# A change to a kernel

A Trainium2 kernel in raw Bass. Each change is traced through the code before it is run; then its result is given, and at the end why.

## The inputs

From the reference program:

~~~python
kernel_name = 'mk_macaron_d2_jaxref_r8_a1fea6'
~~~

The reference program's inputs, by name, type and shape:

~~~text
L0_attn_x: float32 [2, 1024, 128]
L0_attn_Wq: float32 [128, 128]
L0_attn_bq: float32 [128]
L0_attn_Wk: float32 [128, 128]
L0_attn_bk: float32 [128]
L0_attn_Wv: float32 [128, 1024]
L0_attn_bv: float32 [1024]
L0_attn_gamma: float32 [128]
L0_attn_beta: float32 [128]
L0_ffn_W_r: float32 [128, 128]
L0_ffn_W_k: float32 [128, 128]
L0_ffn_W_v: float32 [128, 128]
L0_ffn_mu_r: float32 [128]
L0_ffn_mu_k: float32 [128]
L1_attn_Wq: float32 [128, 128]
L1_attn_Wk: float32 [128, 128]
L1_attn_Wv: float32 [128, 128]
L1_attn_Wbeta: float32 [8, 128]
L1_attn_bbeta: float32 [8]
L1_attn_Walpha: float32 [8, 128]
L1_attn_balpha: float32 [8]
L1_attn_Wo: float32 [128, 128]
L1_attn_bo: float32 [128]
L1_ffn_Wr: float32 [128, 16]
L1_ffn_br: float32 [16]
L1_ffn_W1: float32 [16, 128, 128]
L1_ffn_b1: float32 [16, 128]
L1_ffn_g1: float32 [16, 128]
L1_ffn_be1: float32 [16, 128]
L1_ffn_W2: float32 [16, 128, 128]
L1_ffn_b2: float32 [16, 128]
~~~

## The kernel

This version passes the check below. Parts that the changes do not touch are left out, as marked.

~~~python
from contextlib import ExitStack
import concourse.bass as bass
from concourse import mybir
F32 = mybir.dt.float32
BF16 = mybir.dt.bfloat16
I32 = mybir.dt.int32
ACT = mybir.ActivationFunctionType
ALU = mybir.AluOpType
AX = mybir.AxisListType
P = 128
B, S = 2, 1024
NT = B * S // P
TB = NT // B
# ... lines 14 to 40 left out
def build(nc, A):
    with ExitStack() as ctx:
# ... lines 43 to 48 left out
        xt = sb("xt", [P, B, PAD + S])
# ... lines 50 to 71 left out
        ps = ctx.enter_context(nc.psum_tensor("ps", [P, 8, 512], F32))
        scratch = nc.dram_tensor("att_parts", [B, 2, NH, 3, DK, S], BF16, kind="Internal").ap()
        n_rows = (2 * S // P + NE - 1) * P
        b1_rows = nc.dram_tensor("b1_rows", [NE, P], F32, kind="Internal").ap()
        rows_in = [nc.dram_tensor(f"rows_in{b}", [n_rows, P], F32, kind="Internal").ap() for b in range(B)]
        rows_out = [nc.dram_tensor(f"rows_out{b}", [n_rows, P], F32, kind="Internal").ap() for b in range(B)]
# ... lines 78 to 115 left out
        s_x = [sem(f"x_loaded{half}") for half in range(B)]
# ... lines 117 to 131 left out
        class Steps:
# ... lines 133 to 140 left out
            def advance(self, chain):
                if chain.last:
                    self.eng.wait_ge(self.s, chain.last)
                chain.last = next(chain.steps, None)
                return chain.last is None
            def finish(self, chain):
                while not self.advance(chain):
                    pass
            def finish_both(self, one, other):
                ended = [False, False]
                while not all(ended):
                    for i, chain in enumerate((one, other)):
                        ended[i] = ended[i] or self.advance(chain)
        class Chain:
            def __init__(self, steps):
                self.steps, self.last = steps, 0
        def keep_clock(pe, bank, n):
            for _ in range(n):
                pe.matmul(ps[:, bank, :], zerob[:, 0:P], zerob[:, :], start=True, stop=True)
        def bc(ap, shape):
            return ap.to_broadcast(shape)
        class Norm:
            stat = sem("norm_stats")
            var, root = sem("norm_variance"), sem("norm_root")
            xl_v, xl_a = sem("norm_xl_by_vector"), sem("norm_xl_by_scalar")
            tp = sem("norm_turned")
            xt_v, xt_a = sem("norm_xt_second_half"), sem("norm_xt_first_half")
            def __init__(self, stats, applied=(0, 0), turned=(0, 0), banks=((6, 7), (6, 7)), lag=1):
                self.lag = lag
                self.stats, self.applied, self.turned, self.banks = stats, applied, turned, banks
# ... lines 171 to 175 left out
        def rsqrt(vs, out, v, n, at=12, ti=0):
# ... lines 177 to 185 left out
        STATS_DONE, VARIANCE_DONE, ROOT_DONE = 20, 7, 8
        def norm_pool_root(pool, n, half):
            k = ROOTS.index((n, half))
            pool.wait_ge(Norm.var, k + 1)
            r = rstd[:, TB * half:TB * (half + 1)]
            nc.gpsimd.tensor_tensor(r, small[:, 6, 0:TB], nhalf[:, :], ALU.pow).then_inc(Norm.root, 1)
        def norm_vector_stats(dve, vs, n, half, double, apply=True):
            lo, hi = TB * half, TB * (half + 1)
            for t in range(lo, hi):
                ins = nc.vector.bn_stats(stat[:, t, :], x[:, t, :])
                if t % 2 and t < hi - 1:
                    yield 0
            yield vs.mark(ins)
            me, mo = stat[:, lo:hi, 1], stat[:, lo:hi, 4]
            ve, vo = stat[:, lo:hi, 2], stat[:, lo:hi, 5]
            d, d2, v, v2 = (small[:, i, 0:TB] for i in (4, 5, 6, 7))
            scale, eps = (1.0 + EPS, EPS * EPS / (1.0 + EPS)) if double else (1.0, EPS)
            nc.vector.tensor_tensor(d, me, mo, ALU.subtract)
            nc.vector.scalar_tensor_tensor(out=v2, in0=ve, scalar=P * eps, in1=vo, op0=ALU.add, op1=ALU.add)
            yield vs.mark(nc.vector.tensor_tensor(mean[:, lo:hi], me, mo, ALU.add))
            nc.vector.tensor_scalar(mean[:, lo:hi], mean[:, lo:hi], 0.5, None, ALU.mult)
            yield vs.mark(nc.vector.scalar_tensor_tensor(out=d2, in0=d, scalar=0.25 * scale, in1=d, op0=ALU.mult, op1=ALU.mult))
            r = rstd[:, lo:hi]
            made = nc.vector.scalar_tensor_tensor(out=v, in0=v2, scalar=scale / P, in1=d2, op0=ALU.mult, op1=ALU.add)
            if (n, half) in ROOTS:
                made.then_inc(Norm.var, 1)
                for _ in range(n.lag):
                    yield 0
                dve.wait_ge(Norm.root, ROOTS.index((n, half)) + 1)
            else:
                yield vs.mark(made)
                yield from rsqrt(vs, r, v, TB)
            nc.vector.scalar_tensor_tensor(out=nmr[:, lo:hi], in0=mean[:, lo:hi], scalar=-1.0, in1=r,
                                           op0=ALU.mult, op1=ALU.mult).then_inc(n.stat, 1)
            if not apply:
                return
            for t in range(lo, hi, 2):
                ins = nc.vector.tensor_scalar(xl[:, t, :], x[:, t, :], mean[:, t:t + 1], rstd[:, t:t + 1],
                                              ALU.subtract, ALU.mult)
                if t < hi - 2:
                    yield 0
            ins.then_inc(n.xl_v, 1)
# ... lines 228 to 233 left out
        def norm_tensor(pe, n, half, groups=(0, 1)):
            pe.wait_ge(n.xl_v, n.applied[half] + 1)
            pe.wait_ge(n.xl_a, n.applied[half] + 1)
            for g in groups:
                if n.turned[half]:
                    pe.wait_ge(n.xt_a if g == 0 else n.xt_v, n.turned[half])
                for j in range(4):
                    ins = pe.transpose(ps[:, n.banks[half][g], j * P:(j + 1) * P], xl[:, TB * half + 4 * g + j, :], cc("ident"))
                ins.then_inc(n.tp, 1)
# ... lines 243 to 262 left out
        def norm_scalar_xt(act, n, half, permuted=False, affine=False):
# ... lines 264 to 269 left out
            ins.then_inc(n.xt_a, 1)
        def norm_scalar_xt_second(act, n, half):
            act.wait_ge(n.tp, 2 * n.turned[half] + 2)
            nc.scalar.activation(xt_out(half, 1, False), norm_xt_in(n, half, 1, False), ACT.Copy).then_inc(n.xt_v, 1)
        def norm_vector_xt(dve, n, half, permuted=False, affine=False):
            dve.wait_ge(n.tp, 2 * n.turned[half] + 2)
            if affine:
                ins = nc.vector.tensor_scalar(xt_out(half, 1, permuted), norm_xt_in(n, half, 1, permuted), wc("gamma"),
                                              wc("beta"), ALU.mult, ALU.add)
            else:
                ins = nc.vector.tensor_copy(xt_out(half, 1, permuted), norm_xt_in(n, half, 1, permuted))
            ins.then_inc(n.xt_v, 1)
        class Ffn:
            mixed = sem("f_mixed")
            k, r, v = sem("f_k"), sem("f_r"), sem("f_v")
            relu, ka, rs = sem("f_relu"), sem("f_relu_squared"), sem("f_gate")
            done, added = sem("f_gated"), sem("f_x_added")
            def __init__(self, before, places, k_banks, r_banks, v_banks):
                self.before = before
                self.banks = {"k": k_banks, "r": r_banks, "v": v_banks}
                self.mix0 = 2 * before
                self.xd, self.xr, self.xk = ([arena_f(places[b][i], S) for b in range(B)] for i in range(3))
                self.relu_, self.ka_, self.gate_, self.t_ = (
                    [arena_f(places[q // 2][i] + 512 * (q % 2), 512) for q in range(2 * B)] for i in range(3, 7))
            def bank(self, name, q):
# ... lines 295 to 310 stand in the diff
        def mix_in(half, g, back):
            return xt[:, half, PAD - back + 512 * g:PAD - back + 512 * (g + 1)]
        def ffn_tensor_k(pe, f, half, quads=(0, 1)):
            for q in (2 * half + g for g in quads):
                pe.wait_ge(f.mixed, f.mix0 + 4 * half + 1 + q % 2)
                if half and f.same("k", q, "k", q - 2):
                    pe.wait_ge(f.relu, f.before + q - 1)
                at = 512 * (q % 2)
                pe.matmul(f.bank("k", q), wc("ffn_k"), f.xk[half][:, at:at + 512], start=True, stop=True).then_inc(f.k, 1)
        def ffn_tensor_r(pe, f, half, quads=(0, 1), js=(0, 1, 2, 3)):
            for q in (2 * half + g for g in quads):
                pe.wait_ge(f.mixed, f.mix0 + 4 * half + 3 + q % 2)
                if f.same("r", q, "k", q):
                    pe.wait_ge(f.relu, f.before + q + 1)
                elif half and f.same("r", q, "r", q - 2):
                    pe.wait_ge(f.rs, f.before + q - 1)
                for j in js:
                    at = 512 * (q % 2) + j * P
                    ins = pe.matmul(f.bank("r", q)[:, j * P:(j + 1) * P], f.xr[half][:, at:at + P], wc("ffn_r"),
                                    start=True, stop=True)
                if 3 in js:
                    ins.then_inc(f.r, 1)
        def ffn_tensor_v(pe, f, half, quads=(0, 1), js=(0, 1, 2, 3)):
            for q in (2 * half + g for g in quads):
                pe.wait_ge(f.ka, f.before + q + 1)
                if f.same("v", q, "r", q):
                    pe.wait_ge(f.rs, f.before + q + 1)
                elif half and f.same("v", q, "v", q - 2):
                    pe.wait_ge(f.done, f.before + q - 1)
                for j in js:
                    ins = pe.matmul(f.bank("v", q)[:, j * P:(j + 1) * P], f.ka_[q][:, j * P:(j + 1) * P], wc("ffn_v"),
                                    start=True, stop=True)
                if 3 in js:
                    ins.then_inc(f.v, 1)
        def ffn_scalar_k(act, f, half, quads=(0, 1)):
            for q in (2 * half + g for g in quads):
                act.wait_ge(f.k, f.before + q + 1)
                nc.scalar.activation(f.relu_[q], f.bank("k", q), ACT.Relu).then_inc(f.relu, 1)
                act.wait_ge(f.relu, f.before + q + 1)
                nc.scalar.activation(f.ka_[q], f.relu_[q], ACT.Square).then_inc(f.ka, 1)
        def ffn_scalar_r(act, f, half, quads=(0, 1)):
            for q in (2 * half + g for g in quads):
                act.wait_ge(f.r, f.before + q + 1)
                nc.scalar.activation(f.gate_[q], f.bank("r", q), ACT.Tanh, scale=0.5).then_inc(f.rs, 1)
        def ffn_vector_add(dve, vs, f, half, quads=(0, 1)):
            for q in (2 * half + i for i in quads):
                dve.wait_ge(f.rs, f.before + q + 1)
                dve.wait_ge(f.v, f.before + q + 1)
                nc.vector.scalar_tensor_tensor(out=f.t_[q], in0=f.gate_[q], scalar=1.0, in1=f.bank("v", q), op0=ALU.add,
                                               op1=ALU.mult).then_inc(f.done, 1)
                dve.wait_ge(f.done, f.before + q + 1)
                xq = x[:, 4 * q:4 * q + 4, :]
                nc.vector.scalar_tensor_tensor(
                    out=xq, in0=f.t_[q].rearrange("p (a b) -> p a b", a=4), scalar=0.25, in1=xq,
                    op0=ALU.mult, op1=ALU.add).then_inc(f.added, 1)
                dve.wait_ge(f.added, f.before + q + 1)
        NQ = 4
        a_qs = arena_b(0, B, NH, S)
        a_ks = arena_b(8192, B, NH, S)
# ... lines 370 to 389 left out
        class a:
# ... lines 391 to 393 left out
            stored = [sem(f"a_parts_stored{i}") for i in range(2 * B)]
# ... lines 395 to 404 left out
            done = sem("a_out_normalised")
        HEADS = [(b, h) for b in range(B) for h in range(NH)]
# ... lines 407 to 445 left out
        def att_tensor_project(pe, n, half):
            pe.wait_ge(n.xt_a, n.turned[half] + 1)
            pe.wait_ge(n.xt_v, n.turned[half] + 1)
            for i in range(2):
                att_tensor_qk(pe, half, i)
            att_tensor_v(pe, half)
        V_BANKS = (6, 2)
        def att_tensor_qk(pe, half, i, groups=(0, 1)):
            if half:
                pe.wait_ge(n1.xt_a, n1.turned[1] + 1)
                pe.wait_ge(n1.xt_v, n1.turned[1] + 1)
                if i:
                    pe.wait_ge(a.f32, 1)
            for g in groups:
                ins = pe.matmul(ps[:, (0 if half else 2 * i) + g, :], wc(("att_q", "att_k")[i]),
                                xt[:, half, PAD + 512 * g:PAD + 512 * (g + 1)], start=True, stop=True)
            if 1 in groups:
                ins.then_inc(a.raw, 1)
        def att_tensor_v(pe, half, ts=tuple(range(TB))):
            pe.wait_ge(s_wvs, 2)
            if half:
                pe.wait_ge(a.sel, NSEL)
            for t in ts:
                ins = pe.matmul(ps[:, V_BANKS[half] + t // 4, (t % 4) * P:(t % 4 + 1) * P],
                                xt[:, half, PAD + t * P:PAD + (t + 1) * P], wvs[:, :], start=True, stop=True)
            if TB - 1 in ts:
                ins.then_inc(a.vps, 1)
# ... lines 473 to 480 left out
        def att_tensor_select(pe, i):
            h, first, parts, at, _ = select_of(i)
# ... lines 483 to 518 left out
        def att_vector_rest(dve, half, i):
            u = 2 * half + i
            dve.wait_ge(a.p1, u + 1)
            if half:
                nc.vector.tensor_tensor(a_f1[i], a_f1[i], part_of(1, 3 * i), ALU.subtract).then_inc(a.r1, 1)
            else:
                nc.vector.scalar_tensor_tensor(out=two_banks(a_r[i]), in0=ps[:, 2 * i:2 * i + 2, :], scalar=att_bias(i),
                                               in1=two_banks(part_of(0, 3 * i)), op0=ALU.add, op1=ALU.subtract)\
                    .then_inc(a.r1, 1)
        def att_vector_part3(dve, half, i):
            u = 2 * half + i
            dve.wait_ge(a.r1, u + 1)
            dve.wait_ge(a.p2, u + 1)
            nc.vector.tensor_tensor(part_of(half, 3 * i + 2), a_f1[i] if half else a_r[i], part_of(half, 3 * i + 1),
                                    ALU.subtract).then_inc(a.p3, 1)
# ... lines 534 to 563 left out
        def att_tensor_row(pe, h):
# ... lines 565 to 567 left out
            elif h == 2:
                pe.wait_ge(a.v, 2)
            elif h == 3:
# ... lines 571 to 574 left out
        def att_scalar_row(act, h):
            act.wait_ge(a.rowp, h + 1)
            nc.scalar.activation(a_qs[96:99, 0, h, 0:512], ps[96:99, ROW_BANKS[h], :], ACT.Copy).then_inc(a.rowc, 1)
        def negmax_of(o):
            return a_nm[:, o % 2, :].rearrange("p (h j) -> p h j", h=NQ)
        def att_vector_negmax(dve, vs):
            dve.wait_ge(a.mpu, last_mp[0] + 1)
            nm, r1 = negmax_of(0), a_nmr[:, :, :]
            parts = a_nmb[:, 0, :].rearrange("p (h i j) -> p i h j", h=NQ, i=3)
            vs.step(nc.vector.tensor_copy(parts[:, 0, :], nm))
            vs.step(nc.vector.tensor_tensor(r1, nm, parts[:, 0, :], ALU.subtract))
            vs.step(nc.vector.tensor_copy(parts[:, 1, :], r1))
            nc.vector.tensor_tensor(parts[:, 2, :], r1, parts[:, 1, :], ALU.subtract).then_inc(a.nm, 1)
        LAST_TURNS = {NO - 2: 4, NO - 1: VALUE_BANK}
        def att_tensor(pe, between, ahead, summed):
            class done:
                ring = 0
            def ring_units(upto):
                while done.ring < upto:
                    u = done.ring
                    ahead(pe, 2 * u)
                    ahead(pe, 2 * u + 1)
                    kind, o, k = ring[u]
                    b, h0, half = octet(o)
                    bank = PAIRS[u % 2]
                    if kind == "mp":
                        if o == 0 and k % 4 == 0:
                            pe.wait_ge(a.sel, 3 * (k // 4 + 1))
                        if o == 0 and k == 1:
                            pe.wait_ge(a.v, 1)
                        if k == 0 and o in STACKED:
                            pe.wait_ge(a.stack[o // 2], 16 * STACKED[o])
                        if u == RING_FIRST - 4:
                            pe.wait_ge(a.f32, 2)
                        if RING_FIRST - 4 <= u < RING_FIRST - 1:
                            keep_clock(pe, ROW_BANKS[0], 2)
                        if u >= 2:
                            pe.wait_ge(a.mpu, u - 1)
                        h, j = h0 + k // 4, 4 * half + k % 4
                        for keys in range(2):
                            ins = pe.matmul(ps[:, bank + keys, :], a_qs[0:96, b, h, j * P:(j + 1) * P],
                                            a_ks[0:96, b, h, keys * 512:(keys + 1) * 512], start=True, stop=True)
                        ins.then_inc(a.mp, 1)
                    elif kind == "turn":
                        pe.wait_ge(a.nm, o + 1)
                        pe.wait_ge(a.mpu, u - 1)
                        pe.transpose(ps[0:48, bank, 0:64].bitcast(BF16), a_nmb[:, o % 2, :], identb[:, :])\
                            .then_inc(a.mp, 1)
                    elif kind == "row":
                        pe.wait_ge(a.nm, o + 1)
                        pe.wait_ge(a.mpu, u - 1)
                        for h in range(2):
                            for j in range(4):
                                ins = pe.matmul(ps[96:99, bank + h, j * P:(j + 1) * P], negmax_parts(1)[:, 2 * k + h, :, j],
                                                identb[:, :], start=True, stop=True)
                        ins.then_inc(a.mp, 1)
# ... lines 631 to 634 left out
                    done.ring += 1
# ... lines 636 to 640 left out
            def scores(n):
# ... lines 642 to 646 left out
                elif o == 1:
                    if n == 32:
                        pe.wait_ge(a.mpu, row_at[1] + 1)
                elif n % 32 == 0:
# ... lines 651 to 653 left out
                elif n >= 3:
# ... lines 655 to 674 left out
            keep_clock(pe, ROW_BANKS[0], 4)
# ... lines 676 to 691 left out
            keep_clock(pe, FILL_BANK, 12)
            summed(pe)
            turn_out(NO - 1)
        def att_vector(dve, vs, between, in_last_octet, copied):
            class done:
                ring = 0
            def ring_units(upto):
                while done.ring < upto:
                    u = done.ring
# ... lines 701 to 710 left out
                    elif kind == "turn":
# ... lines 712 to 715 left out
                    elif kind == "row":
# ... lines 717 to 723 left out
                    done.ring += 1
# ... lines 725 to 738 left out
            def out_add(o):
                dve.wait_ge(a.otp, o - NO + 3)
                out_scaled(o, LAST_TURNS[o]).then_inc(a.done, 1)
                dve.wait_ge(a.done, o - NO + 3)
# ... lines 743 to 768 left out
        def att_pool_negmax(pool, gs, octets):
            for o in octets:
# ... lines 771 to 773 left out
                elif o == 3:
                    pool.wait_ge(a.mp, row_at[1] + 1)
                elif o >= 4:
# ... lines 777 to 808 left out
        r_e = [route_f(1388 + 32 * b, 4, TB) for b in range(B)]
        r_slot = [route_f(1452 + 16 * b, 2 * TB).bitcast(I32) for b in range(B)]
        r_tab = [route_f(1484 + 32 * b, 32).bitcast(I32) for b in range(B)]
        r_sel = [route_f(1548 + 64 * b, 2, 32) for b in range(B)]
        r_slotf = route_f(1676, 2 * TB)
        r_end = arena_f(19520, 32, NE)
        r_gt = route_f(0, B, P)
        t_xg = arena_f(0, B, NGR, 4, P)
        t_y = arena_f(8192, 4, 4, P)
        t_yg = arena_f(10240, B, 2, TB, P)
# ... lines 819 to 827 left out
        class Moe:
# ... lines 829 to 834 left out
            rows_sent = [sem(f"e_rows_sent{b}") for b in range(B)]
            added = sem("e_x_added")
            def __init__(self, i, b, n, banks):
# ... lines 838 to 840 left out
                self.all_sent = 16 * 2 * TB * (i // B + 1)
# ... lines 842 to 951 left out
        def moe_pool_send(pool, m, ahead_of={}):
# ... lines 953 to 956 left out
            pool.wait_ge(s_clean, 32 * B)
# ... lines 958 to 998 left out
        def moe_tensor(pe, pair, between):
# ... lines 1000 to 1010 left out
            def hidden(u):
# ... lines 1012 to 1015 left out
                regs = [pe.alloc_register(f"e{u}_{j}") for j in range(4)]
# ... lines 1017 to 1035 left out
            def out(u):
# ... lines 1037 to 1042 left out
                elif u >= u0 + 1 and u != last - 2:
# ... lines 1044 to 1058 left out
            keep_clock(pe, HIDDEN_BANKS[3], 2)
# ... lines 1060 to 1067 left out
            keep_clock(pe, HIDDEN_BANKS[3], 6)
# ... lines 1069 to 1087 left out
        def moe_tensor_b2(pe, pair):
# ... lines 1089 to 1093 left out
            pe.wait_ge(Moe.gwc, pair[1].i // B + 1)
# ... lines 1095 to 1098 left out
        def moe_vector_b2(dve, vs, pair):
# ... lines 1100 to 1105 left out
            turn = pair[1].i // B + 1
            dve.wait_ge(Moe.gwt, turn)
            nc.vector.tensor_copy(r_gt[:, :, :], ps[:, TURN_IN_BANKS[0], 0:B * P].rearrange("p (b t) -> p b t", b=B)).then_inc(Moe.gwc, 1)
# ... lines 1109 to 1174 left out
        def moe_vector_tiles(dve, vs, pair, slots, behind):
# ... lines 1176 to 1203 left out
            for u in range(u0 - 1, last + 1, 2):
# ... lines 1205 to 1208 left out
                if u < u0:
                    vs.finish_both(slots, Chain(rstds(groups[0], groups[-1])))
                else:
                    vs.finish(Chain(rstds(groups[0], groups[-1])))
# ... lines 1213 to 1215 left out
        def moe_vector_add(dve, vs, m, quarters=range(4)):
# ... lines 1217 to 1257 left out
        class l:
# ... lines 1259 to 1272 left out
            done, y = sem("l_projected"), sem("l_x_added")
# ... lines 1274 to 1306 left out
        class LinTensor:
            def __init__(self, pe, b, m):
                self.pe, self.b, self.m = pe, b, m
            def bank(self, kind, i):
# ... lines 1311 to 1317 left out
                elif self.b:
# ... lines 1319 to 1396 left out
            def project(self, half):
# ... lines 1398 to 1404 left out
                ins.then_inc(l.done, 1)
# ... lines 1406 to 1508 left out
        def lin_scalar(act):
            for b in range(B):
# ... lines 1511 to 1522 left out
        class LinVector:
# ... lines 1524 to 1624 left out
            def add(self, half):
                g = 2 * self.b + half
                self.dve.wait_ge(l.done, g + 1)
                xq = x[:, 4 * g:4 * g + 4, :]
                nc.vector.tensor_tensor(xq, xq, ps[:, 4 + g % 2, :].rearrange("p (a b) -> p a b", a=4), ALU.add).then_inc(l.y, 1)
        def lin_vector(dve, vs, m, n, after, m5):
# ... lines 1631 to 1641 left out
            vs.finish(Chain(l0.states()))
# ... lines 1643 to 1645 left out
            norms = Chain(norm_vector_stats(dve, vs, n, 1, False, False))
            for _ in range(6):
                vs.advance(norms)
            l0.mask(2)
            vs.advance(norms)
            l0.mask(3)
            vs.finish(norms)
# ... lines 1653 to 1671 left out
            norms = Chain(norm_vector_stats(dve, vs, after, 0, False))
            for _ in range(4):
                vs.advance(norms)
            vs.finish_both(Chain(l1.states()), norms)
            l1.mask(0)
            l1.mask(1)
            vs.finish(Chain(moe_vector_gap(dve, vs, m5[0])))
            l1.mask(2)
            l1.mask(3)
            vs.finish(Chain(moe_vector_slots(dve, vs, m5[0])))
            l1.mask(4)
            l1.out_in(0)
            l1.mask(5)
            l1.mask(6)
            l1.add(0)
            l1.mask(7)
            l1.out_in(1)
            dve.wait_ge(l.y, 3)
            norms = Chain(norm_vector_stats(dve, vs, after, 1, False))
            for _ in range(2):
                vs.advance(norms)
            l1.add(1)
            dve.wait_ge(l.y, 4)
            for _ in range(ROOT_DONE - 2):
                vs.advance(norms)
            vs.finish(Chain(moe_vector_gap(dve, vs, m5[1])))
            vs.finish(norms)
            slots = Chain(moe_vector_slots(dve, vs, m5[1]))
            for _ in range(SLOT_DONE):
                vs.advance(slots)
# ... lines 1702 to 1708 stand in the diff
        n4 = Norm((8, 9))
        n5 = Norm((10, 11), (8, 9))
        ROOTS = [(n0, 0), (n0, 1), (n1, 0), (n1, 1), (n2, 0), (n3, 0), (n2, 1), (n4, 0), (n4, 1), (n5, 0), (n5, 1)]
        m3 = [Moe(b, b, n3, ((4, 1), (6, 7))[b]) for b in range(B)]
        m5 = [Moe(2 + b, b, n5, (6, 7)) for b in range(B)]
        block = ctx.enter_context(nc.Block())
        @block.sync
        def _(sp):
            for g in range(4):
                sp.dma_start(x[:, 4 * g:4 * g + 4, :],
                             A["x"].rearrange("(t p) d -> p t d", p=P)[:, 4 * g:4 * g + 4, :]).then_inc(s_x[g // 2], 16)
            sp.dma_start(w[:, :], A["wpack"]).then_inc(s_w, 16)
            sp.dma_start(cst[:, :], A["consts"][:, 0:CTOTAL]).then_inc(s_w, 16)
            sp.dma_start(row[:, :], A["rows"].to_broadcast([P, RTOTAL])).then_inc(s_w, 16)
            sp.dma_start(arena_f(28672, NH * P), A["wv"]).then_inc(s_wv, 16)
            sp.dma_start(b1[:, :], A["b1"]).then_inc(s_mix, 16)
            sp.dma_start(b1r[:, :], A["w1"][:, 0, :]).then_inc(s_w10, 16)
            sp.wait_ge(s_set, 4)
            att_sync_ones(sp, 0)
            for i in range(2):
                att_sync_store(sp, 0, i)
            att_sync_back(sp, 0, 0, 0, 512)
            for i in range(2):
                att_sync_back(sp, 0, i, 1)
            sp.wait_ge(n1.stat, n1.stats[1] + 1)
# ... lines 1734 to 1741 left out
            for b in range(B):
# ... lines 1743 to 1765 left out
            for q in range(8):
                sp.wait_ge(Moe.added, 4 * B + q + 1)
# ... lines 1768 to 1792 left out
        def _(pool):
# ... lines 1794 to 1799 left out
            norm_pool_root(pool, n0, 0)
# ... lines 1801 to 1806 left out
            norm_pool_root(pool, n0, 1)
# ... lines 1808 to 1812 left out
            steps = Steps(pool, s_p)
            norm_pool_root(pool, n1, 0)
            norm_pool_root(pool, n1, 1)
            pool.wait_ge(a.v, 2)
            lin_pool_swap(pool)
            out_bias_parts(steps)
            pool.wait_ge(s_set, 9)
            bias_rows(pool, steps)
            att_pool_negmax(pool, steps, range(1, 6))
            norm_pool_root(pool, n2, 0)
            att_pool_negmax(pool, steps, range(6, 7))
            add_bias(pool)
            att_pool_negmax(pool, steps, range(7, NO))
            norm_pool_root(pool, n3, 0)
            norm_pool_root(pool, n2, 1)
            moe_pool_send(pool, m3[0])
            moe_pool_send(pool, m3[1])
            moe_pool_fetch(pool, m3[0])
            moe_pool_fetch(pool, m3[1], {6: lambda: norm_pool_root(pool, n4, 0)})
            norm_pool_root(pool, n4, 1)
            norm_pool_root(pool, n5, 0)
            moe_pool_send(pool, m5[0], {13: lambda: norm_pool_root(pool, n5, 1)})
            moe_pool_send(pool, m5[1])
            moe_pool_fetch(pool, m5[0])
            moe_pool_fetch(pool, m5[1])
# ... lines 1838 to 1852 stand in the diff
                pe.wait_ge(a.mpu, len(ring))
            if n in (215, 217):
                norm_tensor(pe, n2, 0, ((n - 215) // 2,))
            if n in (223, 225):
                ffn_tensor_k(pe, f2, 0, ((n - 223) // 2,))
            if 229 <= n < 233:
                ffn_tensor_r(pe, f2, 0, ((n - 229) // 2,), HALVES[(n + 1) % 2])
            if 236 <= n < 240:
                ffn_tensor_v(pe, f2, 0, ((n - 236) // 2,), HALVES[n % 2])
            if n in (248, 250):
                raw_tensor(pe, 0, 0, lambda g: pe.wait_ge(f2.added, 2 * B + g + 1), ((n - 248) // 2,))
            if 252 <= n < 256:
                pe.wait_ge(a.done, 1)
                moe_tensor_logits(pe, m3[0], ((n - 252) // 2,), HALVES[n % 2])
        def scalar_in_attention(act, p):
            if p in (38, 46):
                att_scalar_part2(act, 1, (p - 38) // 8)
            if p == 198:
                norm_scalar_apply(act, n2, 0)
            if p == 218:
                norm_scalar_xt(act, n2, 0)
            if p in (226, 228):
                ffn_scalar_k(act, f2, 0, ((p - 226) // 2,))
            if p in (233, 235):
                ffn_scalar_r(act, f2, 0, ((p - 233) // 2,))
            if p in (250, 252):
# ... lines 1879 to 1889 stand in the diff
                if u in (38, 42):
                    att_vector_rest(dve, 1, (u - 38) // 4)
                if u in (46, 50):
                    att_vector_part3(dve, 1, (u - 46) // 4)
                if first <= u:
                    vs.advance(stats)
                if u == len(ring) - 1:
                    vs.finish(stats)
            return between
        def vector_in_last_octet(dve, vs, add):
            norm_vector_xt(dve, n2, 0)
            ffn_vector_mix(dve, vs, n2, f2, 0)
            centre_experts(dve, vs)
            add()
            ffn_vector_add(dve, vs, f2, 0)
            vs.finish(Chain(norm_vector_stats(dve, vs, n3, 0, False)))
            vs.finish(Chain(moe_vector_gap(dve, vs, m3[0])))
        def centre_experts(dve, vs):
            dve.wait_ge(s_b1row, 16)
            mw = small[:, 20, 0:NE]
            vs.step(nc.vector.tensor_reduce(mw, w1[:, :, :], AX.X, ALU.add))
            vs.step(nc.vector.tensor_scalar(mw, mw, 1.0 / P, None, ALU.mult))
            nc.vector.tensor_tensor(w1[:, :, :], w1[:, :, :], bc(mw.unsqueeze(2), [P, NE, P]), ALU.subtract).then_inc(s_w1, 1)
        @block.vector
        def _(dve):
            vs = Steps(dve, s_v)
            dve.wait_ge(s_x[0], 32)
            vs.finish(Chain(norm_vector_stats(dve, vs, n0, 0, False)))
            dve.wait_ge(s_x[1], 32)
            norms = Chain(norm_vector_stats(dve, vs, n0, 1, False))
            for _ in range(7):
                vs.advance(norms)
            dve.wait_ge(s_set, 3)
            dve.wait_ge(s_w, 48)
            norm_vector_xt(dve, n0, 0)
            vs.advance(norms)
            ffn_vector_mix(dve, vs, n0, f0, 0)
            lin_vector_centre(dve)
            vs.finish(norms)
            dve.wait_ge(s_wv, 16)
            nc.vector.tensor_reduce(wvs[:, :], arena_f(28672, P, 8), AX.X, ALU.add).then_inc(s_wvs, 1)
# ... lines 1931 to 1963 stand in the diff
                vs.advance(norms)
            for _ in range(SLOT_DONE - 5):
                vs.advance(slots)
            vs.finish(norms)
            ffn_vector_mix(dve, vs, n2, f2, 1)
            vs.finish(slots)
            ffn_vector_add(dve, vs, f2, 1, (0,))
            norms = Chain(norm_vector_stats(dve, vs, n3, 1, False))
            for _ in range(2):
                vs.advance(norms)
            ffn_vector_add(dve, vs, f2, 1, (1,))
            for _ in range(STATS_DONE - 2):
                vs.advance(norms)
            vs.finish(Chain(moe_vector_gap(dve, vs, m3[1])))
            vs.finish(norms)
            slots = Chain(moe_vector_slots(dve, vs, m3[1]))
            for _ in range(SLOT_DONE):
                vs.advance(slots)
            def behind_m3():
                moe_vector_b2(dve, vs, m3)
                moe_vector_b2_add(dve, vs, m3[0])
                moe_vector_add(dve, vs, m3[0])
                norms = Chain(norm_vector_stats(dve, vs, n4, 0, False, False))
                for _ in range(VARIANCE_DONE):
                    vs.advance(norms)
                moe_vector_b2_add(dve, vs, m3[1])
                vs.finish(norms)
            moe_vector_tiles(dve, vs, m3, slots, behind_m3)
            slots = lin_vector(dve, vs, m3, n4, n5, m5)
            def behind_m5():
                moe_vector_b2(dve, vs, m5)
                for m in m5:
                    moe_vector_b2_add(dve, vs, m)
                moe_vector_add(dve, vs, m5[0])
            moe_vector_tiles(dve, vs, m5, slots, behind_m5)
            moe_vector_add(dve, vs, m5[1])
        @block.scalar
        def _(act):
            norm_scalar_apply(act, n0, 0)
            act.wait_ge(s_w, 48)
            norm_scalar_xt(act, n0, 0)
            ffn_scalar_k(act, f0, 0)
# ... lines 2006 to 2018 stand in the diff
            norm_scalar_apply(act, n1, 1)
            for i in range(3, 6):
                att_scalar_select(act, i)
            norm_scalar_xt(act, n1, 1, permuted=True, affine=True)
            for i in range(6, 9):
                att_scalar_select(act, i)
            att_scalar_f32(act, 0)
            for i in range(9, NSEL):
                att_scalar_select(act, i)
            att_scalar_f32(act, 1)
            att_scalar(act, scalar_in_attention)
            act.wait_ge(a.stored[3], 48)
            moe_scalar_gate(act, m3[0])
            norm_scalar_apply(act, n2, 1)
            norm_scalar_xt(act, n2, 1)
            norm_scalar_xt_second(act, n2, 1)
            ffn_scalar_k(act, f2, 1)
            ffn_scalar_r(act, f2, 1)
            raw_scalar(act, 1, 1)
            norm_scalar_apply(act, n3, 1)
            moe_scalar_scales(act, m3[0])
            moe_scalar_gate(act, m3[1])
            moe_scalar(act, m3, lambda: moe_scalar_scales(act, m3[1]))
            lin_scalar(act)
            raw_scalar(act, 2, 0)
            norm_scalar_apply(act, n5, 0)
            moe_scalar_gate(act, m5[0])
            moe_scalar_scales(act, m5[0])
            raw_scalar(act, 3, 1)
            norm_scalar_apply(act, n5, 1)
            moe_scalar_gate(act, m5[1])
            moe_scalar(act, m5, lambda: moe_scalar_scales(act, m5[1]))
        @block.tensor
        def _(pe):
            pe.wait_ge(s_set, 2)
            keep_clock(pe, 0, CLOCK_FILL)
            pe.wait_ge(s_w, 48)
            pe.wait_ge(s_set, 3)
            norm_tensor(pe, n0, 0)
            lin_tensor_sums(pe)
            keep_clock(pe, 0, 3)
            ffn_tensor_k(pe, f0, 0)
            ffn_tensor_r(pe, f0, 0)
# ... lines 2062 to 2077 stand in the diff
            att_tensor(pe, tensor_in_attention, tensor_in_first_octet, lambda pe: moe_tensor_count(pe, m3[0]))
            keep_clock(pe, FILL_BANK, 24)
            norm_tensor(pe, n2, 1)
            keep_clock(pe, FILL_BANK, 6)
            ffn_tensor_k(pe, f2, 1)
            for q in range(2):
                ffn_tensor_r(pe, f2, 1, (q,))
                ffn_tensor_v(pe, f2, 1, (q,))
                if q == 0:
                    moe_tensor_turn_bases(pe, m3[0])
            raw_tensor(pe, 1, 1, lambda g: pe.wait_ge(f2.added, 2 * B + g + 3), (0,))
            keep_clock(pe, FILL_BANK, 1)
            raw_tensor(pe, 1, 1, lambda g: pe.wait_ge(f2.added, 2 * B + g + 3), (1,))
            moe_tensor_logits(pe, m3[1])
            moe_tensor_scales(pe, m3[0])
            keep_clock(pe, FILL_BANK, 10)
            moe_tensor_count(pe, m3[1])
            keep_clock(pe, FILL_BANK, 9)
            def between_m3(k):
                if k == 0:
                    moe_tensor_turn_bases(pe, m3[1])
                else:
                    moe_tensor_scales(pe, m3[1])
            moe_tensor(pe, m3, between_m3)
            moe_tensor_b2(pe, m3)
            pe.wait_ge(t.yc, 2 * NGR)
            def turned_before(g):
                pe.wait_ge(l.y, 2)
                pe.wait_ge(l.dqtc, 2 * B - 1 + g)
# ... lines 2107 to 2120 left out
            def behind_last_chunk(g):
# ... lines 2122 to 2126 left out
                else:
                    keep_clock(pe, 0, 2)
            lin_tensor(pe, m3, routing_m5, behind_last_chunk)
            keep_clock(pe, FILL_BANK, 18)
            moe_tensor_count(pe, m5[1])
            keep_clock(pe, FILL_BANK, 9)
# ... lines 2133 to 2148 left out
    half = DK // 2
# ... lines 2150 to 2162 left out
def kernel(**inputs):
# ... lines 2164 to 2176 left out
    arrays = {
        "x": g["L0_attn_x"].reshape(B * S, P), "wpack": _np.ascontiguousarray(wpack), "consts": shape_constants(_np),
# ... lines 2179 to 2182 left out
    A["out"] = nc.dram_tensor("out_x", (B * S, P), F32, kind="ExternalOutput").ap()
    build(nc, A)
    r = _run(nc, [{f"in_{k}": v for k, v in arrays.items()}], core_ids=[0])
    return r.results[0]["out_x"].reshape(B, S, P)
~~~

## The check

Each version is built for the chip and then run in the instruction-level simulator with its race detector on. The run must end, and the outputs must be finite and agree with the reference within bounds. A version can fail by a data race, a semaphore race, a deadlock, NaN or inf, wrong values, a read of memory that it has not written, or a refusal by the build. The simulator fills memory that was never written with NaN and refuses most reads of bytes that still belong to an earlier tile.

## Change 1, to the kernel above

~~~diff
--- before.py
+++ after.py
@@ -295,16 +295,16 @@
                 return ps[:, self.banks[name][q], :]
             def same(self, one, q, other, r):
                 return r >= 0 and self.banks[one][q] == self.banks[other][r]
-        def ffn_vector_mix(dve, vs, n, f, half):
+        def ffn_vector_mix(dve, vs, n, f, half, k_parts=(0, 1), r_parts=(0, 1)):
             dve.wait_ge(n.xt_a, n.turned[half] + 1)
-            for g in range(2):
+            for g in k_parts:
                 if g:
                     dve.wait_ge(n.xt_v, n.turned[half] + 1)
                 at = slice(512 * g, 512 * (g + 1))
                 vs.step(nc.vector.tensor_tensor(f.xd[half][:, at], mix_in(half, g, 0), mix_in(half, g, 1), ALU.subtract))
                 nc.vector.scalar_tensor_tensor(out=f.xk[half][:, at], in0=f.xd[half][:, at], scalar=wc("mu_k"),
                                                in1=mix_in(half, g, 1), op0=ALU.mult, op1=ALU.add).then_inc(f.mixed, 1)
-            for g in range(2):
+            for g in r_parts:
                 at = slice(512 * g, 512 * (g + 1))
                 nc.vector.scalar_tensor_tensor(out=f.xr[half][:, at], in0=f.xd[half][:, at], scalar=wc("mu_r"),
                                                in1=mix_in(half, g, 1), op0=ALU.mult, op1=ALU.add).then_inc(f.mixed, 1)
@@ -1702,7 +1702,7 @@
             return slots
         def places(*starts):
             return [start + S * i for start, n in starts for i in range(n)]
-        n0, f0 = Norm((0, 1), (0, 1), (0, 1)), Ffn(0, [places((20480, 7)), places((4096, 4), (12288, 3))], (0, 1, 0, 1), (2, 3, 2, 3), (4, 5, 4, 5))
+        n0, f0 = Norm((0, 1), (0, 1), (0, 1)), Ffn(0, [places((20480, 7)), places((4096, 4), (12288, 3))], (0, 1, 4, 5), (2, 3, 4, 5), (4, 5, 4, 5))
         n1 = Norm((2, 3), (2, 3), (2, 3), ((6, 7), (0, 1)))
         n2, f2 = Norm((4, 6), (4, 6), (4, 5), lag=3), Ffn(2 * B, [places((0, 4), (8192, 3)), places((20480, 7))], (6, 7, 6, 7), (6, 7, 2, 3), (6, 7, 0, 5))
         n3 = Norm((5, 7), (5, 7))
@@ -1838,15 +1838,15 @@
         def tensor_in_first_octet(pe, u):
             if u < 24 and u % 2 and u % 8 < 7:
                 att_tensor_select(pe, 3 * (u // 8 + 1) + u % 8 // 2)
-            elif u in (4, 6):
+            elif u in (8, 10):
                 pe.wait_ge(a.r1, 1)
-                norm_tensor(pe, n1, 1, ((u - 4) // 2,))
-            elif u in (10, 12):
-                att_tensor_qk(pe, 1, 0, ((u - 10) // 2,))
-            elif u in (20, 22):
-                att_tensor_qk(pe, 1, 1, ((u - 20) // 2,))
-            elif 24 <= u < 28:
-                att_tensor_v(pe, 1, (2 * u - 48, 2 * u - 47))
+                norm_tensor(pe, n1, 1, ((u - 8) // 2,))
+            elif u in (14, 16):
+                att_tensor_qk(pe, 1, 0, ((u - 14) // 2,))
+            elif u in (22, 24):
+                att_tensor_qk(pe, 1, 1, ((u - 22) // 2,))
+            elif 26 <= u < 30:
+                att_tensor_v(pe, 1, (2 * u - 52, 2 * u - 51))
         HALVES = ((0, 1), (2, 3))
         def tensor_in_attention(pe, n):
             if n == 215:
@@ -1879,11 +1879,13 @@
                 raw_scalar(act, 0, 0, ((p - 250) // 2,))
             if p == NSC:
                 norm_scalar_apply(act, n3, 0)
-        def vector_between(vs):
+        def vector_between(vs, second):
             stats = Chain(norm_vector_stats(nc.vector, vs, n2, 0, False))
             first = out_at[3] + 1
             def between(dve, u):
-                if u == 3:
+                if u == 1:
+                    vs.finish(second)
+                if u == 5:
                     norm_vector_xt(dve, n1, 1, permuted=True, affine=True)
                 if u == 16:
                     att_vector_values(dve, 1)
@@ -1931,33 +1933,32 @@
             nc.vector.tensor_reduce(bvs[:, 0:P], rc("bv").rearrange("p (a b) -> p a b", b=8), AX.X, ALU.add)\
                 .then_inc(s_wvs, 1)
             ffn_vector_add(dve, vs, f0, 0)
-            norm_vector_xt(dve, n0, 1)
-            ffn_vector_mix(dve, vs, n0, f0, 1)
-            vs.finish(Chain(norm_vector_stats(dve, vs, n1, 0, True)))
-            ffn_vector_add(dve, vs, f0, 1, (0,))
+            norms = Chain(norm_vector_stats(dve, vs, n1, 0, True))
+            for _ in range(VARIANCE_DONE):
+                vs.advance(norms)
+            ffn_vector_mix(dve, vs, n0, f0, 1, (0,), ())
             dve.wait_ge(s_get, 1)
             nc.vector.tensor_copy(ge[:, :, :], ps[0:NE, 1, 0:2 * P].rearrange("p (a b) -> p a b", a=2)).then_inc(s_ge, 1)
+            vs.finish(norms)
+            ffn_vector_mix(dve, vs, n0, f0, 1, (1,), ())
             norm_vector_xt(dve, n1, 0, permuted=True, affine=True)
-            ffn_vector_add(dve, vs, f0, 1, (1,))
-            norms = Chain(norm_vector_stats(dve, vs, n1, 1, True))
-            for _ in range(7):
-                vs.advance(norms)
-            att_vector_rest(dve, 0, 0)
-            for _ in range(2):
-                vs.advance(norms)
-            att_vector_rest(dve, 0, 1)
-            att_vector_part3(dve, 0, 0)
-            vs.advance(norms)
-            att_vector_part3(dve, 0, 1)
+            ffn_vector_mix(dve, vs, n0, f0, 1, ())
+            for i in range(2):
+                att_vector_rest(dve, 0, i)
+            for i in range(2):
+                att_vector_part3(dve, 0, i)
             dve.wait_ge(s_wvs, 2)
             att_vector_values(dve, 0)
-            vs.finish(norms)
+            ffn_vector_add(dve, vs, f0, 1)
+            norms = Chain(norm_vector_stats(dve, vs, n1, 1, True))
+            for _ in range(VARIANCE_DONE):
+                vs.advance(norms)
             slots = Chain(moe_vector_slots(dve, vs, m3[0]))
             def behind_last_values():
                 dve.wait_ge(s_set, 7)
                 for _ in range(5):
                     vs.advance(slots)
-            att_vector(dve, vs, vector_between(vs), vector_in_last_octet, behind_last_values)
+            att_vector(dve, vs, vector_between(vs, norms), vector_in_last_octet, behind_last_values)
             dve.wait_ge(a.stored[3], 48)
             norms = Chain(norm_vector_stats(dve, vs, n2, 1, False))
             for _ in range(VARIANCE_DONE):
@@ -2006,13 +2007,14 @@
             ffn_scalar_r(act, f0, 0)
             norm_scalar_apply(act, n0, 1)
             norm_scalar_xt(act, n0, 1)
-            ffn_scalar_k(act, f0, 1)
-            ffn_scalar_r(act, f0, 1)
+            norm_scalar_xt_second(act, n0, 1)
             norm_scalar_apply(act, n1, 0)
             norm_scalar_xt(act, n1, 0, permuted=True, affine=True)
+            ffn_scalar_k(act, f0, 1)
             for i in range(2):
                 att_scalar_part1(act, i)
             for i in range(2):
+                ffn_scalar_r(act, f0, 1, (i,))
                 att_scalar_part2(act, 0, i)
             for i in range(3):
                 att_scalar_select(act, i)
@@ -2062,16 +2064,19 @@
             pe.wait_ge(l.centred, 2)
             ffn_tensor_v(pe, f0, 0)
             norm_tensor(pe, n0, 1)
-            ffn_tensor_k(pe, f0, 1)
-            ffn_tensor_r(pe, f0, 1)
-            ffn_tensor_v(pe, f0, 1)
-            pe.wait_ge(f0.relu, 4)
+            pe.wait_ge(f0.relu, 2)
             for i, name in enumerate(("g1", "be1")):
                 ins = pe.transpose(ps[0:NE, 1, i * P:(i + 1) * P], wc(name), cc("ident"))
             ins.then_inc(s_get, 1)
+            keep_clock(pe, 0, 9)
+            ffn_tensor_k(pe, f0, 1, (0,))
+            keep_clock(pe, 0, 4)
             norm_tensor(pe, n1, 0)
+            ffn_tensor_k(pe, f0, 1, (1,))
             pe.wait_ge(s_ge, 1)
             att_tensor_project(pe, n1, 0)
+            ffn_tensor_r(pe, f0, 1)
+            ffn_tensor_v(pe, f0, 1)
             for i in range(3):
                 att_tensor_select(pe, i)
             pe.wait_ge(a.onesv, 2)
~~~

### Trace

1. The diff, in order.
 - `ffn_vector_mix` gains `k_parts` and `r_parts`. It touches `f.xd`, `f.xk`, `f.xr`, `xt` and `f.mixed`.
 - `f0` banks: k becomes (0,1,4,5), r becomes (2,3,4,5), v stays (4,5,4,5).
 - `tensor_in_first_octet`: the half-1 norm moves to u 8/10, q to 14/16, k to 22/24, v to 26..29.
 - `vector_between` takes a chain `second`, finished at u 1. `norm_vector_xt(n1, 1)` moves to u 5.
 - Vector: the n1 half-0 statistics, the split mix, the attention parts and the values now precede `ffn_vector_add(f0, 1)`.
 - Scalar: `norm_scalar_xt_second(n0, 1)` is added. `ffn_scalar_k/r(f0, 1)` come later.
 - Tensor: the g1/be1 turns come early with `f0.relu` 2. k of half 1 is split, and r and v of half 1 follow the projection.

2. Does `f.mixed` still count in the expected order? Half 0 gives 1..4. The calls `(0,), ()`, then `(1,), ()`, then `()` with default r parts give 5, 6, then 7 and 8. `ffn_tensor_k` waits for 5 and 6, `ffn_tensor_r` for 7 and 8. All increments come from the Vector engine, so the counts hold. The g=1 part waits for `xt_v` 2.

3. Can `xt_v` be met by the wrong increment, now that Scalar adds number 2? `norm_scalar_xt_second` waits for `tp` 4. The tensor engine gives that only after `pe.wait_ge(... n.xt_v, n.turned[half])` with 1, so Vector's first increment comes before it. Increment 3 needs `tp` 6, behind a wait for `xt_v` 2. Closed. `xl_v` number 3 follows the `xt_a` 2 wait in the first mix part, and `norm_tensor(n0, 1)` needed `xl_v` 2 for that.

4. Does stopping at `VARIANCE_DONE` = 7 fit? The yields are three in the tile loop, then three marks, then one lag: seven. The root wait is in the next advance. Pool answers `var` 3 with `root` 3. The `small` rows are not rewritten before `vs.finish(norms)`.

5. Banks 0 and 1. `pe.wait_ge(f0.relu, 2)` covers both half-0 k reads, so the turns into bank 1 and `keep_clock(pe, 0, 9)` are free. The projection overwrites bank 1 after `s_ge` 1. Banks 2 and 3 were read under `rs` 1 and 2. Vector waited for those in `ffn_vector_add(f0, 0)` before it raised `mixed` to 5, and the tensor engine waits for 5.

6. Does k of q=2 in bank 4 overwrite v of q=0? `same("k", 2, "k", 0)` is false (4 against 0), so no `relu` wait is made. `mixed` 5 follows `dve.wait_ge(f.added, 2)`, so v of q=0 and q=1 has been read. r of q=2 matches k of q=2 and waits for `relu` 3. v of q=2 matches r and waits for `rs` 3. q=3 works likewise with 4 in bank 5.

7. Is there a cycle in the prologue? Scalar runs xt(n1,0), k of half 1, part1 twice, then r q=2, part2, r q=3, part2. The tensor engine supplies `tp` 6, k q=3, the projection, then r. Vector supplies `mixed` 6, `xt_v` 3, `mixed` 7 and 8, then the rests and part3s. v of q=2 waits only for Scalar. Every wait has an earlier producer, so no cycle appears.

8. The first octet. `norm_tensor(n1, 1)` runs ahead of ring units 4 and 5 and needs `xl_v` 4 from Vector's `between` at u 1. Vector's u 5 needs `tp` 8, issued ahead of unit 5. The q matmuls come ahead of units 7 and 8, and k ahead of 11 and 12 after `a.f32` 1. The v calls give (0,1), (2,3), (4,5), (6,7) for u 26..29, before Vector's u 16 reads them. Selects end at u 21, so `a.sel` NSEL can be met. These counts close.

9. Who reads banks 4 and 5 last before attention reuses them? `ffn_tensor_v(pe, f0, 1)` writes v of q=2 and q=3 there. The reader is `in1=f.bank("v", q)` in `ffn_vector_add(dve, vs, f0, 1)`, which raises `done` to 3 and 4. Vector now issues it after both `att_vector_part3` and `att_vector_values(dve, 0)`.

10. Which banks does ring unit 0 write? `PAIRS` is left out. Half-0 v occupies 6 and 7, and the ring waits for it only with `if o == 0 and k == 1: pe.wait_ge(a.v, 1)`, so unit 1 is the unit in 6 and 7. Meanwhile half 1 uses 0 and 1 for turns and q/k, and 2 and 3 for v. The latter is held back by `pe.wait_ge(a.sel, NSEL)`, which points to selects in 2 and 3. Unit 0, with its `bank + keys` pair, is therefore left with 4 and 5. This is an inference from the printed waits, but each points the same way.

11. What orders unit 0 after the reads of step 9? Its printed waits are `a.sel` 3 and `a.stack[0]`. The `mpu` wait starts at `u >= 2`. `a.sel` 3 comes from Scalar's first three selects, whose preceding printed work is the part2s and r of q=3; none waits for `f.done`. The stack comes from sync stores and loads, which precede `sp.wait_ge(n1.stat, ...)` and can depend on the parts, all raised before the add. `a.onesv` 2 precedes the ring; its producer is left out. It cannot need half-1 values, since those come at ring unit 16.

12. Did the old order close this? There `ffn_vector_add(dve, vs, f0, 1, (1,))` preceded `att_vector_rest` and `att_vector_part3` on Vector, so parts reaching the selects and stores implied that v had been read. Moving the add behind the parts and values removes that chain. The tensor engine's own v writes are in order with unit 0, but Vector's read is not. The Trainium skill's PSUM page states that a TensorE write and a VectorE read on one bank and quadrant must be guarded by a semaphore.

13. Could the DMA round trip close it? Duration is no ordering edge. Units 2 and later are safe: `a.mpu` 1 is raised by Vector after the add.

14. SBUF. The f0 half-1 tensors at 4096..8191 and 12288..15359 now live beside the attention parts. The homes of `part_of`, `a_r` and the values are left out, so nothing is concluded.

15. Weighing. The counts, splits and bank changes hold, and no deadlock is found. The one open access is ring unit 0 writing banks 4 and 5 against `ffn_vector_add(f0, 1)` reading v of q=2 and q=3. The expected first failure is an unordered PSUM access. The doubt lies in the omitted `PAIRS`, the select waits and the `onesv` producer.

Verdict before the run: it fails with a data race (chance of passing: 39 in 100).

### Result

The version failed with a data race.

~~~text
PsumBankConflict: PSUM bank conflict (core 0): PE WRITE(ps) and the earlier DVE READ(ps) both use PSUM bank 4, partitions 0-31, and nothing orders them: the earlier instruction is DVE instruction #86 and engine PE is only synchronized with DVE instructions through #84.
Prior Instruction I-960 : DVE TensorScalarPtr wait:S[f_v]>=3 out=[dt.float32@arena_set+14336:[[32128, 128], [1, 512]]] in=[dt.float32@arena_set+13312:[[32128, 128], [1, 512]], 1, dt.float32@ps_set+2048:[[4096, 128], [1, 512]]] op0=AluOpType.add reverse0=False op1=AluOpType.mult reverse1=False apply_transpose=False is_tensor_scalar_addr=False is_scalar_tensor_tensor=True is_tensor_tensor_scan=False negate_second_output=False  update:S[f_gated]++1
Current Instruction I-4689 :  PE Matmult wait:S[a_rows_in]>=3 out=[dt.float32@ps_set+2048:[[4096, 128], [1, 512]]] in=[dt.bfloat16@arena_set+16384:[[64256, 96], [1, 512]], dt.bfloat16@arena_set:[[64256, 96], [1, 128]]] start_tensor_calc=True stop_tensor_calc=True tile_size=(128, 128) tile_position=(0, 0) 
~~~

## Trying a fix

Steps 9 to 12 found this: DVE #86 is the q=2 gated multiply reading bank 4; PE, at its `a_rows_in` 3 wait, knows DVE only through #84. PE needs `f0.done` 4 before the ring, which also covers q=3 in bank 5.

~~~diff
--- before.py
+++ after.py
@@ -2081,4 +2081,5 @@
                 att_tensor_select(pe, i)
             pe.wait_ge(a.onesv, 2)
+            pe.wait_ge(f0.done, 4)
             att_tensor(pe, tensor_in_attention, tensor_in_first_octet, lambda pe: moe_tensor_count(pe, m3[0]))
             keep_clock(pe, FILL_BANK, 24)
~~~

`done` 3 and 4 are raised by the two reads of banks 4 and 5, so ring unit 0 follows both. Vector reaches them with the projection, r and v that PE issued earlier, so no cycle is seen. The count is safe: f2's increments come after attention has begun. The left-out arena homes and select waits could still hide a second race, but the new edge leaves the moved work in place, and passing is likely. Chance of passing: 80 in 100.

The patched version passed the check.

The run confirms that `pe.wait_ge(f0.done, 4)` orders ring unit 0 after the q=2 and q=3 reads; the patched version was not run on a chip. It cures the fault and keeps the whole change. Placed before `att_tensor`, it also holds what `att_tensor` issues before unit 0, such as `att_tensor_select(pe, 3)`, so any overlap of that work with the adds is given up. The patch uses printed names only, but the cause does not rest on printed lines alone: `PAIRS` and the waits inside the selects are left out, and it is the message that gives bank 4 and shows that no earlier wait covers the read.

## Why change 1 failed

A tensor write into a PSUM bank needs a semaphore edge, direct or through other engines, from the last vector read of that bank; the Trainium skill's PSUM page asks for such a guard by bank and quadrant. Before the change, both adds preceded the rests and part3s on Vector, so the waits that led to the ring likely implied the reads.

The increments of `f0.done` sit on the reading instructions, so a wait for the fourth one means that both reads have completed. On a chip an overlap raises `PSUM_COLLISION` and corrupts the read, and an earlier write replaces v. How often the timing would allow that is not run.

The trace in hindsight. The trace's verdict and the forecast of the try were right, by the real cause. Steps 9 to 12 decided it, and these findings in them hold: the late reader, the missing `mpu` wait at unit 0 and the lost Vector order. Step 10 inferred banks 4 and 5 because `PAIRS` is left out; the message confirms bank 4. Step 11 rested partly on left-out producers of `onesv` and the stack, and the message settles that none of the waits up to the write reached the read. Step 11 also listed an `a.stack[0]` wait that unit 0 probably does not make: that wait would stand last before the write and count in multiples of 16, while the message shows a wait for 3 on the write. `STACKED` is left out, so the printed code does not settle this, and the verdict does not depend on it. The arena doubt of step 14 draws no objection in the patched version, and no second fault showed.

To carry over. When a read of a PSUM bank is moved later past work that other engines wait for, find the bank's next write by another engine and check that a wait at or before that write still covers the read, directly or through other engines. Check the first trips of a ring separately where its reuse wait starts only at a later unit.
